# DLRM tower: eighth table moved to the one-hot path, first table load split and spread over two DMA queues, weight loads issued last

A Trainium2 kernel in raw Bass, reviewed for correctness before it was run.

## The reference

~~~python
import numpy as np
import jax
import jax.numpy as jnp
def _softmax(x, axis=-1):
    return jax.nn.softmax(x, axis=axis)
def _gelu(x):
    return jax.nn.gelu(x, approximate=True)
def _silu(x):
    return jax.nn.silu(x)
def _sigmoid(x):
    return jax.nn.sigmoid(x)
def _layernorm(x, axis=-1, eps=1e-05):
    m = jnp.mean(x, axis=axis, keepdims=True)
    v = jnp.var(x, axis=axis, keepdims=True)
    return (x - m) / jnp.sqrt(v + eps)
def _scatter_add(tgt, idx, src, axis=0):
    return tgt.at[idx].add(src)
def _segment_sum(src, seg, n):
    return jax.ops.segment_sum(src, seg, n)
kernel_name = 'mk_dlrm_tower_d1_rec_r8_1bae0b'
def setup_inputs(seed: int=0):
    np.random.seed(seed)
    _w = jnp.asarray
    def _rec_inputs():
        import jax
        import jax.numpy as jnp
        _tk = jax.random.key(seed)
        ids = jnp.stack([jax.random.randint(jax.random.fold_in(_tk, 200 + f), (512,), 0, v, jnp.int32) for f, v in enumerate([1250, 125000, 12500, 1000, 12500, 12500, 1000, 1250, 1000, 1250, 12500, 1250, 12500, 1000, 12500, 12500, 1000, 12500, 12500, 1000, 1000, 1000, 1000, 1000, 1000, 1000])], axis=1)
        tbl_0 = 0.05 * jax.random.normal(jax.random.fold_in(_tk, 500 + 0), (1250, 128), jnp.float32)
        tbl_1 = 0.05 * jax.random.normal(jax.random.fold_in(_tk, 500 + 1), (125000, 128), jnp.float32)
        tbl_2 = 0.05 * jax.random.normal(jax.random.fold_in(_tk, 500 + 2), (12500, 128), jnp.float32)
        tbl_3 = 0.05 * jax.random.normal(jax.random.fold_in(_tk, 500 + 3), (1000, 128), jnp.float32)
        tbl_4 = 0.05 * jax.random.normal(jax.random.fold_in(_tk, 500 + 4), (12500, 128), jnp.float32)
        tbl_5 = 0.05 * jax.random.normal(jax.random.fold_in(_tk, 500 + 5), (12500, 128), jnp.float32)
        tbl_6 = 0.05 * jax.random.normal(jax.random.fold_in(_tk, 500 + 6), (1000, 128), jnp.float32)
        tbl_7 = 0.05 * jax.random.normal(jax.random.fold_in(_tk, 500 + 7), (1250, 128), jnp.float32)
        tbl_8 = 0.05 * jax.random.normal(jax.random.fold_in(_tk, 500 + 8), (1000, 128), jnp.float32)
        tbl_9 = 0.05 * jax.random.normal(jax.random.fold_in(_tk, 500 + 9), (1250, 128), jnp.float32)
        tbl_10 = 0.05 * jax.random.normal(jax.random.fold_in(_tk, 500 + 10), (12500, 128), jnp.float32)
        tbl_11 = 0.05 * jax.random.normal(jax.random.fold_in(_tk, 500 + 11), (1250, 128), jnp.float32)
        tbl_12 = 0.05 * jax.random.normal(jax.random.fold_in(_tk, 500 + 12), (12500, 128), jnp.float32)
        tbl_13 = 0.05 * jax.random.normal(jax.random.fold_in(_tk, 500 + 13), (1000, 128), jnp.float32)
        tbl_14 = 0.05 * jax.random.normal(jax.random.fold_in(_tk, 500 + 14), (12500, 128), jnp.float32)
        tbl_15 = 0.05 * jax.random.normal(jax.random.fold_in(_tk, 500 + 15), (12500, 128), jnp.float32)
        tbl_16 = 0.05 * jax.random.normal(jax.random.fold_in(_tk, 500 + 16), (1000, 128), jnp.float32)
        tbl_17 = 0.05 * jax.random.normal(jax.random.fold_in(_tk, 500 + 17), (12500, 128), jnp.float32)
        tbl_18 = 0.05 * jax.random.normal(jax.random.fold_in(_tk, 500 + 18), (12500, 128), jnp.float32)
        tbl_19 = 0.05 * jax.random.normal(jax.random.fold_in(_tk, 500 + 19), (1000, 128), jnp.float32)
        tbl_20 = 0.05 * jax.random.normal(jax.random.fold_in(_tk, 500 + 20), (1000, 128), jnp.float32)
        tbl_21 = 0.05 * jax.random.normal(jax.random.fold_in(_tk, 500 + 21), (1000, 128), jnp.float32)
        tbl_22 = 0.05 * jax.random.normal(jax.random.fold_in(_tk, 500 + 22), (1000, 128), jnp.float32)
        tbl_23 = 0.05 * jax.random.normal(jax.random.fold_in(_tk, 500 + 23), (1000, 128), jnp.float32)
        tbl_24 = 0.05 * jax.random.normal(jax.random.fold_in(_tk, 500 + 24), (1000, 128), jnp.float32)
        tbl_25 = 0.05 * jax.random.normal(jax.random.fold_in(_tk, 500 + 25), (1000, 128), jnp.float32)
        _rk = jax.random.fold_in(_tk, 7)
        r_dense_features = -0.000520686 + 1.00062 * jax.random.normal(jax.random.fold_in(_rk, 101), (512, 128), jnp.float32)
        W_top1 = 0.0405887 * jax.random.normal(jax.random.fold_in(_tk, 801), (607, 512), jnp.float32)
        W_top2 = 0.0441942 * jax.random.normal(jax.random.fold_in(_tk, 802), (512, 256), jnp.float32)
        W_top3 = 0.0625 * jax.random.normal(jax.random.fold_in(_tk, 803), (256, 1), jnp.float32)
        b_top1 = jnp.zeros((512,), jnp.float32)
        b_top2 = jnp.zeros((256,), jnp.float32)
        return (r_dense_features, ids, tbl_0, tbl_1, tbl_2, tbl_3, tbl_4, tbl_5, tbl_6, tbl_7, tbl_8, tbl_9, tbl_10, tbl_11, tbl_12, tbl_13, tbl_14, tbl_15, tbl_16, tbl_17, tbl_18, tbl_19, tbl_20, tbl_21, tbl_22, tbl_23, tbl_24, tbl_25, W_top1, b_top1, W_top2, b_top2, W_top3)
    r_dense_features, ids, tbl_0, tbl_1, tbl_2, tbl_3, tbl_4, tbl_5, tbl_6, tbl_7, tbl_8, tbl_9, tbl_10, tbl_11, tbl_12, tbl_13, tbl_14, tbl_15, tbl_16, tbl_17, tbl_18, tbl_19, tbl_20, tbl_21, tbl_22, tbl_23, tbl_24, tbl_25, W_top1, b_top1, W_top2, b_top2, W_top3 = _rec_inputs()
    def _L0_rec_setup():
        import jax, jax.numpy as jnp
        import numpy as np
        F = 26
        B, D = (2048, 128)
        _IU0, _IU1 = np.triu_indices(F + 1, k=1)
        _IU0 = jnp.asarray(_IU0)
        _IU1 = jnp.asarray(_IU1)
        key = jax.random.key(seed)
        k1, k2 = jax.random.split(key)
        dense_features = jax.random.normal(k1, (B, D), dtype=jnp.float32)
        sparse_features = jax.random.normal(k2, (B, F, D), dtype=jnp.float32)
        return {'dense_features': dense_features, 'sparse_features': sparse_features}
    _L0_rec_all = _L0_rec_setup()
    _L0_rec_in = {k: v for k, v in _L0_rec_all.items() if k in ()}
    del _L0_rec_all
    return {'r_dense_features': r_dense_features, 'ids': ids, 'tbl_0': tbl_0, 'tbl_1': tbl_1, 'tbl_2': tbl_2, 'tbl_3': tbl_3, 'tbl_4': tbl_4, 'tbl_5': tbl_5, 'tbl_6': tbl_6, 'tbl_7': tbl_7, 'tbl_8': tbl_8, 'tbl_9': tbl_9, 'tbl_10': tbl_10, 'tbl_11': tbl_11, 'tbl_12': tbl_12, 'tbl_13': tbl_13, 'tbl_14': tbl_14, 'tbl_15': tbl_15, 'tbl_16': tbl_16, 'tbl_17': tbl_17, 'tbl_18': tbl_18, 'tbl_19': tbl_19, 'tbl_20': tbl_20, 'tbl_21': tbl_21, 'tbl_22': tbl_22, 'tbl_23': tbl_23, 'tbl_24': tbl_24, 'tbl_25': tbl_25, 'W_top1': W_top1, 'b_top1': b_top1, 'W_top2': W_top2, 'b_top2': b_top2, 'W_top3': W_top3}
def reference(r_dense_features, ids, tbl_0, tbl_1, tbl_2, tbl_3, tbl_4, tbl_5, tbl_6, tbl_7, tbl_8, tbl_9, tbl_10, tbl_11, tbl_12, tbl_13, tbl_14, tbl_15, tbl_16, tbl_17, tbl_18, tbl_19, tbl_20, tbl_21, tbl_22, tbl_23, tbl_24, tbl_25, W_top1, b_top1, W_top2, b_top2, W_top3):
    import jax
    import jax.numpy as jnp
    def _L0_rec_ref(dense_features, sparse_features):
        import jax, jax.numpy as jnp
        import numpy as np
        F = 26
        B, D = (2048, 128)
        _IU0, _IU1 = np.triu_indices(F + 1, k=1)
        _IU0 = jnp.asarray(_IU0)
        _IU1 = jnp.asarray(_IU1)
        combined = jnp.concatenate([dense_features[:, None, :], sparse_features], axis=1)
        interactions = jnp.einsum('bfd,bgd->bfg', combined, combined)
        interactions_flat = interactions[:, _IU0, _IU1]
        return jnp.concatenate([dense_features, interactions_flat], axis=1)
    e = jnp.stack([tbl_0[ids[:, 0]], tbl_1[ids[:, 1]], tbl_2[ids[:, 2]], tbl_3[ids[:, 3]], tbl_4[ids[:, 4]], tbl_5[ids[:, 5]], tbl_6[ids[:, 6]], tbl_7[ids[:, 7]], tbl_8[ids[:, 8]], tbl_9[ids[:, 9]], tbl_10[ids[:, 10]], tbl_11[ids[:, 11]], tbl_12[ids[:, 12]], tbl_13[ids[:, 13]], tbl_14[ids[:, 14]], tbl_15[ids[:, 15]], tbl_16[ids[:, 16]], tbl_17[ids[:, 17]], tbl_18[ids[:, 18]], tbl_19[ids[:, 19]], tbl_20[ids[:, 20]], tbl_21[ids[:, 21]], tbl_22[ids[:, 22]], tbl_23[ids[:, 23]], tbl_24[ids[:, 24]], tbl_25[ids[:, 25]]], axis=1)
    z = _L0_rec_ref(r_dense_features, e)
    z = z.reshape(z.shape[0], -1)
    h = jnp.concatenate([z, r_dense_features], axis=1)
    h = jnp.maximum(h @ W_top1 + b_top1, 0.0)
    h = jnp.maximum(h @ W_top2 + b_top2, 0.0)
    y = h @ W_top3
    return y
_drawn_inputs = setup_inputs
def setup_inputs(seed=0):
    import zlib
    import numpy as np
    out = dict(_drawn_inputs(seed))
    spreads = {'b_top1': (0.0, 0.1), 'b_top2': (0.0, 0.1)}
    factors = {}
    for name, (base, spread) in spreads.items():
        noise = np.random.default_rng([zlib.crc32(name.encode()), seed]).standard_normal(out[name].shape)
        drawn = base * np.exp(spread * noise) if base else spread * noise
        out[name] = jnp.asarray(drawn.astype(out[name].dtype))
    for name, factor in factors.items():
        out[name] = (out[name] * factor).astype(out[name].dtype)
    return out
~~~

## The kernel before

This version passed the check below.

~~~python
import numpy as np
import concourse.bass as bass
from concourse import mybir
from contextlib import ExitStack
F32 = mybir.dt.float32
F32R = mybir.dt.float32r
I32 = mybir.dt.int32
ALU = mybir.AluOpType
ACT = mybir.ActivationFunctionType
B, D, NT = 512, 128, 26
ROWS = [1250, 125000, 12500, 1000, 12500, 12500, 1000, 1250, 1000, 1250, 12500, 1250, 12500, 1000,
        12500, 12500, 1000, 12500, 12500, 1000, 1000, 1000, 1000, 1000, 1000, 1000]
N_ONEHOT = 7
SMALL = [f for f in range(NT) if ROWS[f] == 1000]
ONEHOT = SMALL[len(SMALL) - N_ONEHOT:]
GATHERED = [f for f in range(NT) if f not in ONEHOT]
NG = len(GATHERED)
F = NT + 1
SLOTS = [0] + [f + 1 for f in GATHERED + ONEHOT]
TILES = B // 128
CHUNK = 4
CHUNKS = [(c, min(c + CHUNK, NG + 1)) for c in range(0, NG + 1, CHUNK)]
NC_T = len(CHUNKS)
R = 8
GRP = 32
FP = F - 1
PW = 4 * FP
BANKS = GRP // 4
BLOCKS = [(g, n, g + n - 1) for g, n in [(1, 2)] + [(g, 4) for g in range(3, 23, 4)] + [(23, 2), (25, 2)]]
ZOFF = [sum(n * w for _, n, w in BLOCKS[:i]) for i in range(len(BLOCKS) + 1)]
ZC = -(-ZOFF[-1] // 128)
H1, H2 = 512, 256
N1, N2 = H1 // 128, H2 // 128
def schedule():
    steps, q = [], 0
    for i in range(N_ONEHOT):
        steps.append(("onehot", i))
        if i > 0:
            steps.append(("chunk", q))
            q += 1
    for t in range(TILES):
        while q < NC_T * (t + 1):
            steps.append(("chunk", q))
            q += 1
        rest = [[] for _ in range(BANKS)]
        if t:
            half = len(BLOCKS) // 4
            rest = [[("turn", t - 1, k) for k in range(half * i, half * (i + 1))] for i in range(4)]
            rest += [[(s, t - 1)] for s in ("fold", "top1", "top2", "top3")]
        for b in range(BANKS):
            steps.append(("gram", t, b))
            steps += rest[b]
            if t < TILES - 1 and b in (1, 2, 4, 5, 6) and q < NC_T * (t + 2):
                steps.append(("chunk", q))
                q += 1
    steps += [("turn", TILES - 1, k) for k in range(len(BLOCKS))]
    return steps + [(s, TILES - 1) for s in ("fold", "top1", "top2", "top3")]
STEPS = schedule()
FLIPS = {step: n + 1 for n, step in enumerate(x for x in STEPS if x[0] in ("chunk", "fold"))}
XG_RING = 10
OH_RING = 16
TAB_RING = 3
def build(nc, tables, onehot_tables, gather_ids, onehot_ids, dense, w1z, w1d, w2, w3, b1, b2, out):
    with ExitStack() as ctx:
        def sb(name, shape, dt=F32):
            return ctx.enter_context(nc.sbuf_tensor(name, shape, dt))
        def bank(name):
            return ctx.enter_context(nc.psum_tensor(name, [128, 512], F32))
        def sem(name):
            return ctx.enter_context(nc.semaphore(name))
        xT = sb("xT", [128, TILES, GRP, F, 4])
        tab = sb("tab", [128, TAB_RING, R, D])
        tab_ids = sb("tab_ids", [128, TAB_RING, B], I32)
        th = sb("th", [128, 2, R, D], F32R)
        tl = sb("tl", [128, 2, R, D], F32R)
        oh = sb("oh", [128, OH_RING, B], F32R)
        xg = sb("xg", [128, XG_RING, CHUNK, D])
        dn = sb("dn", [128, TILES, D])
        gids = sb("gids", [128, TILES * NG], I32)
        gram_sb = sb("gram_sb", [PW, 2, 4 * FP, GRP])
        z = sb("z", [128, 128 * ZC])
        zT = sb("zT", [128, ZC, 128])
        w1z_sb = sb("w1z_sb", [128, ZC, H1])
        w1d_sb = sb("w1d_sb", [128, 2, H1])
        w2_sb = sb("w2_sb", [128, N1, H2])
        small = sb("small", [128, N2 + N1 + N2])
        w3_sb, b1_sb, b2_sb = small[:, 0:N2], small[:, N2:N2 + N1], small[:, N2 + N1:]
        h1 = sb("h1", [128, N1, 128])
        h2 = sb("h2", [128, N2, 128])
        ident = sb("ident", [128, 128])
        rowno = sb("rowno", [128, R])
        rowneg = sb("rowneg", [128, 1])
        y = sb("y", [1, B])
        wide = [bank(f"wide{i}") for i in range(4)]
        flip = [bank(f"flip{i}") for i in range(2)]
        prod = [bank(f"prod{i}") for i in range(2)]
        gids_in, dense_in, w1_in, w2_in, small_in = map(sem, ("gids_in", "dense_in", "w1_in", "w2_in", "small_in"))
        tab_in = [sem(f"tab_in{i}") for i in range(TAB_RING)]
        xg_in = [sem(f"xg_in{i}") for i in range(XG_RING)]
        ident_zero, ident_ready, rowno_ready = sem("ident_zero"), sem("ident_ready"), sem("rowno_ready")
        rowneg_ready = sem("rowneg_ready")
        th_ready, tl_ready = sem("th_ready"), sem("tl_ready")
        oh_dve, oh_act, distance = sem("oh_dve"), sem("oh_act"), sem("distance")
        oh_used, oh_out = sem("oh_used"), sem("oh_out")
        flipped, flip_out = sem("flipped"), sem("flip_out")
        prod_done, prod_out_act, prod_out_dve = sem("prod_done"), sem("prod_out_act"), sem("prod_out_dve")
        turned, z_act, z_dve = sem("turned"), sem("z_act"), sem("z_dve")
        wd_ready = sem("wd_ready")
        top1_done, h1_act, h1_dve = sem("top1_done"), sem("h1_act"), sem("h1_dve")
        top2_done, h2_act, h2_dve = sem("top2_done"), sem("h2_act"), sem("h2_dve")
        top3_done, y_ready, y_out = sem("top3_done"), sem("y_ready"), sem("y_out")
        def gathers_through(q):
            return sum(CHUNKS[k % NC_T][1] - max(CHUNKS[k % NC_T][0], 1) for k in range(q % XG_RING, q + 1, XG_RING))
        def quadrant_copy(copy, k, s):
            g0, n, w = BLOCKS[k]
            rows = slice(32 * s, 32 * s + 32)
            return copy(z[rows, ZOFF[k]:ZOFF[k + 1]].rearrange("p (g f) -> p g f", f=w),
                        wide[k % 4][rows, 0:128 * n].rearrange("p (g c) -> p g c", c=128)[:, :, s:4 * w:4])
        block = ctx.enter_context(nc.Block())
        @block.sync
        def _(sp):
            def load_table(i):
                if i >= TAB_RING:
                    sp.wait_ge(tl_ready, i - TAB_RING + 4)
                    sp.wait_ge(oh_dve, (R - 1) * (i - TAB_RING + 1))
                    sp.wait_ge(oh_act, i - TAB_RING + 1)
                sp.dma_start(tab_ids[:, i % TAB_RING, :],
                             onehot_ids[i:i + 1, :].to_broadcast((128, B))).then_inc(tab_in[i % TAB_RING], 16)
                sp.dma_start(tab[:, i % TAB_RING, :, :], onehot_tables[i]).then_inc(tab_in[i % TAB_RING], 16)
            sp.dma_start(gids[:, :], gather_ids).then_inc(gids_in, 16)
            load_table(0)
            load_table(1)
            sp.dma_start(dn[:, :, :], dense).then_inc(dense_in, 16)
            load_table(2)
            sp.dma_start(w1d_sb[:, :, :], w1d).then_inc(w1_in, 16)
            for i in range(TAB_RING, N_ONEHOT):
                load_table(i)
                if i == TAB_RING:
                    sp.dma_start(w1z_sb[:, :, :], w1z).then_inc(w1_in, 16)
                    sp.dma_start(w2_sb[:, :, :], w2).then_inc(w2_in, 16)
                    sp.dma_start(w3_sb, w3).then_inc(small_in, 16)
                    sp.dma_start(b1_sb, b1).then_inc(small_in, 16)
                    sp.dma_start(b2_sb, b2).then_inc(small_in, 16)
            sp.wait_ge(y_ready, TILES)
            sp.dma_start(out, y[:, :]).then_inc(y_out, 16)
            sp.wait_ge(y_out, 16)
        @block.gpsimd
        def _(pool):
            nc.gpsimd.iota(rowno[:, :], [[1, R]], base=0, channel_multiplier=R,
                           allow_small_or_imprecise_dtypes=True).then_inc(rowno_ready, 1)
            nc.gpsimd.memset(ident[:, :], 0.0).then_inc(ident_zero, 1)
            pool.wait_ge(ident_zero, 1)
            nc.gpsimd.affine_select(out=ident[:, :], in_=ident[:, :], compare_op=ALU.not_equal, fill=1.0, base=0,
                                    pattern=[[-1, 128]], channel_multiplier=1).then_inc(ident_ready, 1)
            pool.wait_ge(gids_in, 16)
            for q in range(TILES * NC_T):
                t, (lo, hi) = q // NC_T, CHUNKS[q % NC_T]
                if q >= XG_RING:
                    pool.wait_ge(flipped, FLIPS["chunk", q - XG_RING])
                for s in range(max(lo, 1), hi):
                    n = t * NG + s - 1
                    pool.indirect_dma_start(xg[:, q % XG_RING, s - lo, :], None, tables[s - 1],
                                            bass.IndirectOffsetOnAxis(ap=gids[:, n:n + 1], axis=0)
                                            ).then_inc(xg_in[q % XG_RING], 16)
        @block.scalar
        def _(act):
            def table_hi(i):
                act.wait_ge(tab_in[i % TAB_RING], 32 * (i // TAB_RING + 1))
                if i >= 2:
                    act.wait_ge(oh_used, R * (i - 1))
                for r in range(0, R, R if i else R // 4):
                    part = slice(r, r + (R if i else R // 4))
                    nc.scalar.copy(th[:, i % 2, part, :], tab[:, i % TAB_RING, part, :]).then_inc(th_ready, 1)
            def last_onehot(i):
                n = R * i + R - 1
                if n >= OH_RING:
                    act.wait_ge(oh_used, n - OH_RING + 1)
                nc.scalar.activation(oh[:, n % OH_RING, :], tab_ids[:, i % TAB_RING, :], ACT.Abs,
                                     bias=rowneg[:, :]).then_inc(distance, 1)
                act.wait_ge(distance, i + 1)
                nc.scalar.activation(oh[:, n % OH_RING, :], oh[:, n % OH_RING, :].bitcast(F32), ACT.Relu,
                                     bias=1.0, scale=-1.0).then_inc(oh_act, 1)
            act.wait_ge(rowno_ready, 1)
            nc.scalar.mul(rowneg[:, :], rowno[:, R - 1:R], -1.0).then_inc(rowneg_ready, 1)
            table_hi(0)
            act.wait_ge(rowneg_ready, 1)
            last_onehot(0)
            for step in STEPS:
                kind, t = step[0], step[1]
                if kind == "onehot":
                    if t + 1 < N_ONEHOT:
                        table_hi(t + 1)
                        last_onehot(t + 1)
                    act.wait_ge(oh_used, R * (t + 1))
                    nc.scalar.copy(xT[:, :, :, NG + 1 + t, :].rearrange("p t j s -> p (t j) s"),
                                   wide[t % 4][:, 0:B].rearrange("p (j s) -> p j s", s=4)).then_inc(oh_out, 1)
                elif kind == "chunk":
                    tile, (lo, hi) = t // NC_T, CHUNKS[t % NC_T]
                    act.wait_ge(flipped, FLIPS[step])
                    nc.scalar.copy(xT[:, tile, :, lo:hi, :].rearrange("p j f s -> p f j s"),
                                   flip[FLIPS[step] % 2][:, 0:128 * (hi - lo)].rearrange("p (f j s) -> p f j s", j=GRP, s=4)
                                   ).then_inc(flip_out, 1)
                elif kind == "gram" and step[2] % 2:
                    b = step[2]
                    act.wait_ge(prod_done, BANKS * t + b + 1)
                    if t >= 2:
                        act.wait_ge(turned, len(BLOCKS) * (t - 1))
                    nc.scalar.copy(gram_sb[:, t % 2, :, 4 * b:4 * b + 4],
                                   prod[b % 2][0:PW, 0:4 * PW].rearrange("p (j c) -> p c j", j=4)
                                   ).then_inc(prod_out_act, 1)
                elif kind == "turn":
                    k = step[2]
                    act.wait_ge(turned, len(BLOCKS) * t + k + 1)
                    if t:
                        act.wait_ge(flipped, FLIPS["fold", t - 1])
                    quadrant_copy(nc.scalar.copy, k, 0)
                    quadrant_copy(nc.scalar.copy, k, 1).then_inc(z_act, 1)
                elif kind == "fold":
                    act.wait_ge(flipped, FLIPS[step])
                    nc.scalar.copy(zT[:, :, :],
                                   flip[FLIPS[step] % 2][:, 0:128 * ZC].rearrange("p (c b) -> p c b", b=128)
                                   ).then_inc(flip_out, 1)
                elif kind == "top1":
                    if t == 0:
                        act.wait_ge(small_in, 48)
                    for n in range(0, N1, 2):
                        act.wait_ge(top1_done, N1 * t + n + 1)
                        nc.scalar.activation(h1[:, n, :], wide[n][:, 0:128], ACT.Relu,
                                             bias=b1_sb[:, n:n + 1]).then_inc(h1_act, 1)
                elif kind == "top2":
                    act.wait_ge(top2_done, N2 * t + 1)
                    nc.scalar.activation(h2[:, 0, :], wide[0][:, 0:128], ACT.Relu, bias=b2_sb[:, 0:1]
                                         ).then_inc(h2_act, 1)
                elif kind == "top3":
                    act.wait_ge(top3_done, t + 1)
                    nc.scalar.copy(y[:, 128 * t:128 * t + 128], wide[2][0:1, 0:128]).then_inc(y_ready, 1)
        @block.vector
        def _(dve):
            def table_lo(i, part):
                nc.vector.tensor_tensor(tl[:, i % 2, part, :], tab[:, i % TAB_RING, part, :],
                                        th[:, i % 2, part, :].bitcast(F32), ALU.subtract).then_inc(tl_ready, 1)
            def onehot_columns(i, j):
                n = R * i + j
                if n >= OH_RING:
                    dve.wait_ge(oh_used, n - OH_RING + 1)
                nc.vector.tensor_scalar(oh[:, n % OH_RING, :], tab_ids[:, i % TAB_RING, :], rowno[:, j:j + 1],
                                        None, ALU.is_equal).then_inc(oh_dve, 1)
            def build_onehot(i):
                dve.wait_ge(th_ready, i + 4)
                if i >= 2:
                    dve.wait_ge(oh_used, R * (i - 1))
                table_lo(i, slice(0, R))
                for j in range(R - 1):
                    onehot_columns(i, j)
            dve.wait_ge(rowno_ready, 1)
            dve.wait_ge(tab_in[0], 32)
            for part in range(4):
                for j in range(R // 4 * part, min(R // 4 * (part + 1), R - 1)):
                    onehot_columns(0, j)
                dve.wait_ge(th_ready, part + 1)
                table_lo(0, slice(R // 4 * part, R // 4 * (part + 1)))
            for step in STEPS:
                kind, t = step[0], step[1]
                if kind == "onehot":
                    if t + 1 < N_ONEHOT:
                        build_onehot(t + 1)
                    else:
                        dve.wait_ge(w1_in, 32)
                        nc.vector.tensor_tensor(w1d_sb[:, 0, :], w1d_sb[:, 0, :], w1d_sb[:, 1, :], ALU.add
                                                ).then_inc(wd_ready, 1)
                elif kind == "gram" and step[2] % 2 == 0:
                    b = step[2]
                    dve.wait_ge(prod_done, BANKS * t + b + 1)
                    if t >= 2:
                        dve.wait_ge(turned, len(BLOCKS) * (t - 1))
                    nc.vector.tensor_copy(gram_sb[:, t % 2, :, 4 * b:4 * b + 4],
                                          prod[b % 2][0:PW, 0:4 * PW].rearrange("p (j c) -> p c j", j=4)
                                          ).then_inc(prod_out_dve, 1)
                elif kind == "turn":
                    k = step[2]
                    dve.wait_ge(turned, len(BLOCKS) * t + k + 1)
                    if t:
                        dve.wait_ge(flipped, FLIPS["fold", t - 1])
                    quadrant_copy(nc.vector.tensor_copy, k, 2)
                    quadrant_copy(nc.vector.tensor_copy, k, 3).then_inc(z_dve, 1)
                elif kind == "top1":
                    if t == 0:
                        dve.wait_ge(small_in, 48)
                    for n in range(1, N1, 2):
                        dve.wait_ge(top1_done, N1 * t + n + 1)
                        nc.vector.tensor_scalar(h1[:, n, :], wide[n][:, 0:128], b1_sb[:, n:n + 1], 0.0,
                                                ALU.add, ALU.max).then_inc(h1_dve, 1)
                elif kind == "top2":
                    dve.wait_ge(top2_done, N2 * t + 2)
                    nc.vector.tensor_scalar(h2[:, 1, :], wide[1][:, 0:128], b2_sb[:, 1:2], 0.0,
                                            ALU.add, ALU.max).then_inc(h2_dve, 1)
        @block.tensor
        def _(pe):
            pe.wait_ge(ident_ready, 1)
            for step in STEPS:
                kind, t = step[0], step[1]
                if kind == "onehot":
                    if t:
                        pe.wait_ge(tl_ready, t + 4)
                    if t >= 4:
                        pe.wait_ge(oh_out, t - 3)
                    acc = wide[t % 4][:, 0:B]
                    for j in range(R):
                        n = R * t + j
                        if t == 0:
                            pe.wait_ge(tl_ready, j // (R // 4) + 1)
                        if j < R - 1:
                            pe.wait_ge(oh_dve, (R - 1) * t + j + 1)
                        else:
                            pe.wait_ge(oh_act, t + 1)
                        nc.tensor.matmul(acc, th[:, t % 2, j, :], oh[:, n % OH_RING, :], start=(j == 0), stop=False)
                        nc.tensor.matmul(acc, tl[:, t % 2, j, :], oh[:, n % OH_RING, :], start=False,
                                         stop=(j == R - 1)).then_inc(oh_used, 1)
                elif kind == "chunk":
                    tile, (lo, hi) = t // NC_T, CHUNKS[t % NC_T]
                    pe.wait_ge(xg_in[t % XG_RING], 16 * gathers_through(t))
                    if t == 0:
                        pe.wait_ge(dense_in, 16)
                    if FLIPS[step] > 2:
                        pe.wait_ge(flip_out, FLIPS[step] - 2)
                    for s in range(lo, hi):
                        src = dn[:, tile, :] if s == 0 else xg[:, t % XG_RING, s - lo, :]
                        last = nc.tensor.transpose(flip[FLIPS[step] % 2][:, 128 * (s - lo):128 * (s - lo) + 128], src,
                                                   ident[:, :])
                    last.then_inc(flipped, 1)
                elif kind == "gram":
                    b = step[2]
                    if b == 0:
                        pe.wait_ge(flip_out, FLIPS["chunk", NC_T * (t + 1) - 1])
                        pe.wait_ge(oh_out, N_ONEHOT)
                    if BANKS * t + b >= 2:
                        pe.wait_ge(prod_out_act if b % 2 else prod_out_dve, (BANKS * t + b) // 2)
                    for j in range(4 * b, 4 * b + 4):
                        last = nc.tensor.matmul(prod[b % 2][0:PW, PW * (j % 4):PW * (j % 4) + PW],
                                                xT[:, t, j, 0:FP, :].rearrange("p f s -> p (f s)"),
                                                xT[:, t, j, 1:F, :].rearrange("p f s -> p (f s)"),
                                                start=True, stop=True)
                    last.then_inc(prod_done, 1)
                elif kind == "turn":
                    k = step[2]
                    n0 = len(BLOCKS) * t + k
                    if k == 0 and t:
                        pe.wait_ge(y_ready, t)
                    if k == 0:
                        pe.wait_ge(prod_out_act, BANKS // 2 * (t + 1))
                        pe.wait_ge(prod_out_dve, BANKS // 2 * (t + 1))
                    if n0 >= 4:
                        pe.wait_ge(z_act, n0 - 3)
                        pe.wait_ge(z_dve, n0 - 3)
                    g0, n, w = BLOCKS[k]
                    rows = max(4 * w, 68)
                    for g in range(n):
                        col = 4 * (g0 + g - 1)
                        last = nc.tensor.transpose(
                            wide[k % 4][:, 128 * g:128 * g + rows],
                            gram_sb[0:rows, t % 2, col:col + 4, :].rearrange("p s j -> p (s j)"),
                            ident[0:rows, 0:rows])
                    last.then_inc(turned, 1)
                elif kind == "fold":
                    pe.wait_ge(z_act, len(BLOCKS) * (t + 1))
                    pe.wait_ge(z_dve, len(BLOCKS) * (t + 1))
                    pe.wait_ge(flip_out, FLIPS[step] - 2)
                    for c in range(ZC):
                        last = nc.tensor.transpose(flip[FLIPS[step] % 2][:, 128 * c:128 * c + 128],
                                                   z[:, 128 * c:128 * c + 128], ident[:, :])
                    last.then_inc(flipped, 1)
                elif kind == "top1":
                    if t == 0:
                        pe.wait_ge(w1_in, 32)
                        pe.wait_ge(wd_ready, 1)
                    for n in range(N1):
                        nc.tensor.matmul(wide[n][:, 0:128], w1d_sb[:, 0, 128 * n:128 * n + 128],
                                         xT[:, t, :, 0, :].rearrange("p j s -> p s j"), start=True, stop=False)
                    pe.wait_ge(flip_out, FLIPS["fold", t])
                    for n in range(N1):
                        for c in range(ZC):
                            last = nc.tensor.matmul(wide[n][:, 0:128], w1z_sb[:, c, 128 * n:128 * n + 128],
                                                    zT[:, c, :], start=False, stop=(c == ZC - 1))
                        last.then_inc(top1_done, 1)
                elif kind == "top2":
                    pe.wait_ge(h1_act, N1 // 2 * (t + 1))
                    pe.wait_ge(h1_dve, N1 // 2 * (t + 1))
                    if t == 0:
                        pe.wait_ge(w2_in, 16)
                    for m in range(N2):
                        for n in range(N1):
                            last = nc.tensor.matmul(wide[m][:, 0:128], w2_sb[:, n, 128 * m:128 * m + 128],
                                                    h1[:, n, :], start=(n == 0), stop=(n == N1 - 1))
                        last.then_inc(top2_done, 1)
                elif kind == "top3":
                    if t == 0:
                        pe.wait_ge(small_in, 48)
                    for m in range(N2):
                        pe.wait_ge(h2_dve if m else h2_act, t + 1)
                        last = nc.tensor.matmul(wide[2][0:1, 0:128], w3_sb[:, m:m + 1], h2[:, m, :],
                                                start=(m == 0), stop=(m == N2 - 1))
                    last.then_inc(top3_done, 1)
def pair_rows():
    i0, i1 = np.triu_indices(F, k=1)
    row = {(a, b): D + n for n, (a, b) in enumerate(zip(i0.tolist(), i1.tolist()))}
    rows = []
    for g0, n, w in BLOCKS:
        for g in range(g0, g0 + n):
            for f in range(w):
                pair = (min(SLOTS[g], SLOTS[f]), max(SLOTS[g], SLOTS[f]))
                rows.append(row[pair] if f < g else -1)
    return np.array(rows + [-1] * (128 * ZC - len(rows)))
def kernel(**inputs):
    import concourse.bacc as _bacc
    from concourse import mybir as _mybir
    from concourse.bass_utils import run_bass_kernel_spmd as _run
    a = {n: np.asarray(v) for n, v in inputs.items()}
    ids = a["ids"].reshape(TILES, 4, GRP, NT).transpose(0, 2, 1, 3).reshape(TILES, 128, NT)
    dense = a["r_dense_features"].reshape(TILES, 4, GRP, D).transpose(2, 1, 0, 3).reshape(128, TILES, D)
    one = np.zeros((N_ONEHOT, 128 * R, D), np.float32)
    for i, f in enumerate(ONEHOT):
        one[i, :ROWS[f]] = a[f"tbl_{f}"]
    W1 = a["W_top1"]
    rows = pair_rows()
    w1z = np.zeros((128 * ZC, H1), np.float32)
    w1z[rows >= 0] = W1[rows[rows >= 0]]
    arrays = {f"table_{f}": a[f"tbl_{f}"] for f in GATHERED}
    arrays["onehot_tables"] = one.reshape(N_ONEHOT, 128, R * D)
    arrays["gather_ids"] = ids[:, :, GATHERED].transpose(1, 0, 2).reshape(128, TILES * NG)
    arrays["onehot_ids"] = ids[:, :, ONEHOT].transpose(2, 0, 1).reshape(N_ONEHOT, B)
    arrays["dense"] = dense
    arrays["w1z"] = w1z.reshape(ZC, 128, H1).transpose(1, 0, 2)
    arrays["w1d"] = np.stack([W1[:D], W1[-D:]], axis=1)
    arrays["w2"] = a["W_top2"].reshape(N1, 128, H2).transpose(1, 0, 2)
    arrays["w3"] = a["W_top3"].reshape(N2, 128).T
    arrays["b1"] = a["b_top1"].reshape(N1, 128).T
    arrays["b2"] = a["b_top2"].reshape(N2, 128).T
    arrays = {n: np.ascontiguousarray(v) for n, v in arrays.items()}
    nc = _bacc.Bacc("TRN2", target_bir_lowering=False, num_devices=1)
    ap = {n: nc.dram_tensor(n, v.shape, _mybir.dt.from_np(v.dtype), kind="ExternalInput").ap()
          for n, v in arrays.items()}
    out = nc.dram_tensor("out", (1, B), _mybir.dt.float32, kind="ExternalOutput").ap()
    build(nc, [ap[f"table_{f}"] for f in GATHERED], *(ap[n] for n in (
        "onehot_tables", "gather_ids", "onehot_ids", "dense", "w1z", "w1d", "w2", "w3", "b1", "b2")), out)
    r = _run(nc, [arrays], core_ids=[0])
    return r.results[0]["out"].reshape(B, 1)
~~~

## The change

One more 1000-row embedding table moves from indirect gathers to the one-hot matmul path, so GpSimd issues fewer gathers. The start is shortened: table 0 arrives in two halves with a semaphore each, while its ids and the gather ids are loaded from the ScalarE queue in parallel. The MLP weights, which are needed late, are issued after all one-hot tables so that they do not delay them. Table 0 no longer counts on `tab_in[0]`, and `tab_count` gives the adjusted totals.

~~~diff
--- before.py
+++ after.py
@@ -9,9 +9,9 @@
 ACT = mybir.ActivationFunctionType
 B, D, NT = 512, 128, 26
 ROWS = [1250, 125000, 12500, 1000, 12500, 12500, 1000, 1250, 1000, 1250, 12500, 1250, 12500, 1000,
         12500, 12500, 1000, 12500, 12500, 1000, 1000, 1000, 1000, 1000, 1000, 1000]
-N_ONEHOT = 7
+N_ONEHOT = 8
 SMALL = [f for f in range(NT) if ROWS[f] == 1000]
 ONEHOT = SMALL[len(SMALL) - N_ONEHOT:]
 GATHERED = [f for f in range(NT) if f not in ONEHOT]
 NG = len(GATHERED)
@@ -94,8 +94,9 @@
         wide = [bank(f"wide{i}") for i in range(4)]
         flip = [bank(f"flip{i}") for i in range(2)]
         prod = [bank(f"prod{i}") for i in range(2)]
         gids_in, dense_in, w1_in, w2_in, small_in = map(sem, ("gids_in", "dense_in", "w1_in", "w2_in", "small_in"))
+        first_in, first_ids_in = [sem(f"first_in{i}") for i in range(2)], sem("first_ids_in")
         tab_in = [sem(f"tab_in{i}") for i in range(TAB_RING)]
         xg_in = [sem(f"xg_in{i}") for i in range(XG_RING)]
         ident_zero, ident_ready, rowno_ready = sem("ident_zero"), sem("ident_ready"), sem("rowno_ready")
         rowneg_ready = sem("rowneg_ready")
@@ -108,8 +109,10 @@
         wd_ready = sem("wd_ready")
         top1_done, h1_act, h1_dve = sem("top1_done"), sem("h1_act"), sem("h1_dve")
         top2_done, h2_act, h2_dve = sem("top2_done"), sem("h2_act"), sem("h2_dve")
         top3_done, y_ready, y_out = sem("top3_done"), sem("y_ready"), sem("y_out")
+        def tab_count(i):
+            return 32 * (i // TAB_RING + (i % TAB_RING > 0))
         def gathers_through(q):
             return sum(CHUNKS[k % NC_T][1] - max(CHUNKS[k % NC_T][0], 1) for k in range(q % XG_RING, q + 1, XG_RING))
         def quadrant_copy(copy, k, s):
             g0, n, w = BLOCKS[k]
@@ -126,22 +129,22 @@
                     sp.wait_ge(oh_act, i - TAB_RING + 1)
                 sp.dma_start(tab_ids[:, i % TAB_RING, :],
                              onehot_ids[i:i + 1, :].to_broadcast((128, B))).then_inc(tab_in[i % TAB_RING], 16)
                 sp.dma_start(tab[:, i % TAB_RING, :, :], onehot_tables[i]).then_inc(tab_in[i % TAB_RING], 16)
-            sp.dma_start(gids[:, :], gather_ids).then_inc(gids_in, 16)
-            load_table(0)
+            for half in range(2):
+                rows = slice(R // 2 * half, R // 2 * (half + 1))
+                sp.dma_start(tab[:, 0, rows, :], onehot_tables[0][:, rows, :]).then_inc(first_in[half], 16)
             load_table(1)
             sp.dma_start(dn[:, :, :], dense).then_inc(dense_in, 16)
             load_table(2)
-            sp.dma_start(w1d_sb[:, :, :], w1d).then_inc(w1_in, 16)
             for i in range(TAB_RING, N_ONEHOT):
                 load_table(i)
-                if i == TAB_RING:
-                    sp.dma_start(w1z_sb[:, :, :], w1z).then_inc(w1_in, 16)
-                    sp.dma_start(w2_sb[:, :, :], w2).then_inc(w2_in, 16)
-                    sp.dma_start(w3_sb, w3).then_inc(small_in, 16)
-                    sp.dma_start(b1_sb, b1).then_inc(small_in, 16)
-                    sp.dma_start(b2_sb, b2).then_inc(small_in, 16)
+            sp.dma_start(w1d_sb[:, :, :], w1d).then_inc(w1_in, 16)
+            sp.dma_start(w1z_sb[:, :, :], w1z).then_inc(w1_in, 16)
+            sp.dma_start(w2_sb[:, :, :], w2).then_inc(w2_in, 16)
+            sp.dma_start(w3_sb, w3).then_inc(small_in, 16)
+            sp.dma_start(b1_sb, b1).then_inc(small_in, 16)
+            sp.dma_start(b2_sb, b2).then_inc(small_in, 16)
             sp.wait_ge(y_ready, TILES)
             sp.dma_start(out, y[:, :]).then_inc(y_out, 16)
             sp.wait_ge(y_out, 16)
         @block.gpsimd
@@ -164,13 +167,16 @@
                                             ).then_inc(xg_in[q % XG_RING], 16)
         @block.scalar
         def _(act):
             def table_hi(i):
-                act.wait_ge(tab_in[i % TAB_RING], 32 * (i // TAB_RING + 1))
+                if i:
+                    act.wait_ge(tab_in[i % TAB_RING], tab_count(i))
                 if i >= 2:
                     act.wait_ge(oh_used, R * (i - 1))
                 for r in range(0, R, R if i else R // 4):
                     part = slice(r, r + (R if i else R // 4))
+                    if i == 0:
+                        act.wait_ge(first_in[r // (R // 2)], 16)
                     nc.scalar.copy(th[:, i % 2, part, :], tab[:, i % TAB_RING, part, :]).then_inc(th_ready, 1)
             def last_onehot(i):
                 n = R * i + R - 1
                 if n >= OH_RING:
@@ -179,12 +185,15 @@
                                      bias=rowneg[:, :]).then_inc(distance, 1)
                 act.wait_ge(distance, i + 1)
                 nc.scalar.activation(oh[:, n % OH_RING, :], oh[:, n % OH_RING, :].bitcast(F32), ACT.Relu,
                                      bias=1.0, scale=-1.0).then_inc(oh_act, 1)
+            act.dma_start(tab_ids[:, 0, :], onehot_ids[0:1, :].to_broadcast((128, B))).then_inc(first_ids_in, 16)
+            act.dma_start(gids[:, :], gather_ids).then_inc(gids_in, 16)
             act.wait_ge(rowno_ready, 1)
             nc.scalar.mul(rowneg[:, :], rowno[:, R - 1:R], -1.0).then_inc(rowneg_ready, 1)
             table_hi(0)
             act.wait_ge(rowneg_ready, 1)
+            act.wait_ge(first_ids_in, 16)
             last_onehot(0)
             for step in STEPS:
                 kind, t = step[0], step[1]
                 if kind == "onehot":
@@ -252,9 +261,9 @@
                 table_lo(i, slice(0, R))
                 for j in range(R - 1):
                     onehot_columns(i, j)
             dve.wait_ge(rowno_ready, 1)
-            dve.wait_ge(tab_in[0], 32)
+            dve.wait_ge(first_ids_in, 16)
             for part in range(4):
                 for j in range(R // 4 * part, min(R // 4 * (part + 1), R - 1)):
                     onehot_columns(0, j)
                 dve.wait_ge(th_ready, part + 1)
@@ -424,9 +433,9 @@
     rows = pair_rows()
     w1z = np.zeros((128 * ZC, H1), np.float32)
     w1z[rows >= 0] = W1[rows[rows >= 0]]
     arrays = {f"table_{f}": a[f"tbl_{f}"] for f in GATHERED}
-    arrays["onehot_tables"] = one.reshape(N_ONEHOT, 128, R * D)
+    arrays["onehot_tables"] = one.reshape(N_ONEHOT, 128, R, D)
     arrays["gather_ids"] = ids[:, :, GATHERED].transpose(1, 0, 2).reshape(128, TILES * NG)
     arrays["onehot_ids"] = ids[:, :, ONEHOT].transpose(2, 0, 1).reshape(N_ONEHOT, B)
     arrays["dense"] = dense
     arrays["w1z"] = w1z.reshape(ZC, 128, H1).transpose(1, 0, 2)
~~~

## The check

The check is the build for the chip, then a run in the instruction-level simulator with its race detector on. The run must end, and the outputs must be finite and agree with the reference within bounds. The ways it can end:

A. it passes
B. a data race: two accesses to the same memory (SBUF, PSUM or DRAM) that nothing orders, a PSUM bank conflict among them
C. a semaphore race: a wait that different increments can meet, or an increment or clear that is not ordered with a wait and can change what the wait sees
D. deadlock or hang: instructions wait on each other for ever, whether the build finds the cycle, the simulator stops, or the run times out
E. NaN or inf turns up in an output or on the way
F. wrong values: finite, but they differ from the reference by more than the check allows
G. a read of memory that was never written or still holds another tile's data, or an access out of bounds
H. the build refuses the kernel: no space, an operand or instruction that the hardware rules do not allow, or a check of the builder such as low-precision accumulation
I. the chip stops the program with an error

## The review, before the run

**Table ring counts (riskiest).** Table 0 no longer increments `tab_in[0]`. Each `load_table` call adds 32.
- Slot 0 gets tables 3 and 6, for totals of 32 and 64. `tab_count(3)` = 32·(1+0) = 32 and `tab_count(6)` = 64.
- Slot 1 gets tables 1, 4 and 7, for 32, 64 and 96. `tab_count` gives 32, 64 and 32·(2+1) = 96.
- Slot 2 gets tables 2 and 5, for 32 and 64, which also match.

Each wait asks for everything issued so far on that semaphore. The next load into the slot is held by `sp.wait_ge(oh_act, i - TAB_RING + 1)`, which follows ACT's wait, so later increments cannot meet an earlier wait.

**Table 0 readers.** `table_hi(0)` waits on `first_in[r // (R // 2)]` for r = 0, 2, 4, 6, giving indices 0, 0, 1, 1. These match the halves, rows 0–3 and 4–7. DVE's `table_lo(0, ...)` reads `tab` after `th_ready`, which ACT posts after that wait. The ids have two direct readers. DVE has `dve.wait_ge(first_ids_in, 16)` before its columns, and ACT has the same wait before `last_onehot(0)`.

**Overwriting slot 0.** `load_table(3)` waits for `tl_ready` ≥ 4, `oh_dve` ≥ 7 and `oh_act` ≥ 1. These follow all reads of table 0 and its ids, and transitively the completion of the three first DMAs, including the one on the ACT queue. WAR and WAW are both closed.

**Gather ids.** The load moved to the ACT queue, and `pool.wait_ge(gids_in, 16)` still guards the only reader.

**Weights.** `w1d` and `w1z` now follow `load_table(7)`. That load needs `tl_ready` ≥ 8, `oh_dve` ≥ 35 and `oh_act` ≥ 5, all from tables 0–4. DVE first waits for `w1_in` at the step `("onehot", 7)`, after building table 7, so there is no cycle. The totals of 32, 16 and 48 are unchanged.

**N_ONEHOT = 8.** `ONEHOT` is 16 and 19–25, and NG = 18. The chunks are (0,4), (4,8), (8,12), (12,16), (16,19), so NC_T stays 5. The last chunk has three slots. `gathers_through` counts 3 for it, the transposes fill 384 columns, and the ACT copy reads `128 * (hi - lo)` = 384. Gathered slots end at 18 and one-hot slots are 19–26, which fits F = 27.

**Schedule.** Seven chunks now sit among the one-hot steps, then 7, 8 and 9 in tile 0's grams, then five each for tiles 1 and 2. That is 20 in total. The order of chunks and folds in `FLIPS` is unchanged, so flip parity holds. Chunks 0–9 need no ring wait. Chunk 10's gathers wait on chunk 0, whose flip depends on nothing later.

**PSUM.** `wide[t % 4]` is reused under `pe.wait_ge(oh_out, t - 3)`. Gram waits for `oh_out` ≥ 8 before turns reuse the banks. `prod` is untouched.

**One-hot ring.** For n ≥ 16 both writers wait for `oh_used` ≥ n − 15. `th` and `tl` reuse waits for 8·(i−1). ACT at step t needs only PE work through table t, whose operands already exist, so there is no deadlock.

**Layouts.** `one.reshape(N_ONEHOT, 128, R, D)` keeps row 8p + r, matching `rowno`. Both the half loads and the whole loads have equal shapes. `pair_rows` follows `SLOTS`, and the host id layouts follow `GATHERED` and `ONEHOT`.

**Uninitialised reads.** The z blocks sum to 384 = 3·128, so `z` is fully written. Padded table rows are zeros.

**Space and rules.** SBUF is about 191 KiB per partition and `gids` shrinks. The Trainium skill's SBUF page gives about 208 KiB usable. There are about 50 semaphores. The skill's DMA page allows plain copies from ACT's hardware queue, and neither new ACT DMA casts.

**Numerics.** Table 16 uses the same hi/lo float32r split as the other seven one-hot tables.

The place that deserves the least trust is the shifted `tab_in[0]` count together with table 0's separate semaphores. The numbers close it.

A 93%, B 2%, C 1%, D 1%, E 0.5%, F 1%, G 0.5%, H 1%, I 0%.

Forecast: A.

## The result

The version passed the check.

## Which parts matter

Each of these was run through the same check:

- the change without its part at lines 130 to 143 (from `sp.dma_start(gids[:, :], gather_ids).then_inc(gids_in, 16)`) of the kernel before: failed with a data race ("RaceCondition: Single-core race (core 0) / WRITE(tab_ids) without proper synchronization with prior op WRITE(tab_ids) that updates first_ids_in to 16, but this WRITE only waited on first_ids_in >= 0. Both are SDMA packets (numbered per (queue, engine) ring, over the whole run, in the order their producers registered them): prior is packets on HWDGE queue of Activation (qActDynamicHW) engines 0,1,2,3,4,5,6,7,8,9,10,11,12,13,14,15 (#0 on engine 0); current is packets on HWDGE queue of SP (qSPDynamicHW) engines 0,1,2,3,4,5,6,7,8,9,10,11,12,13,14,15 (#1 on e")
- the change without its part at lines 168 to 173 (from `act.wait_ge(tab_in[i % TAB_RING], 32 * (i // TAB_RING + 1))`) of the kernel before: deadlocked ("DeadlockException: Deadlock detected! / simulate(): machine quiescent with 21 timeline(s) still parked — deadlock: /   core 0 I-212: parked on SemWait { wait: SyncWait { sync_type: semaphore, id: 132, ant_name: Some("flipped"), wait_mode: sem_ge_imm, wait_value: Some(1), wait_reg: None }, receive_overhead_ns: 8 }")
- the change without its part at lines 183 to 187 (from `act.wait_ge(rowno_ready, 1)`) of the kernel before: read memory that it had not written, or went out of bounds ("RuntimeError: Attempt to read data for sbuf tensor tab_ids (id: 8) accessed memory that's uninitialized")

## Why

The version passed, and three runs each with one part left out failed in three different ways. Those parts are needed together.

**Table 0's ids have exactly one writer.** `act.dma_start(tab_ids[:, 0, :], ...)` writes slot 0 and posts `first_ids_in`. Both readers wait for 16 of it: DVE with `dve.wait_ge(first_ids_in, 16)`, ACT with `act.wait_ge(first_ids_in, 16)` before `last_onehot(0)`. The next writer of the slot is SP's `load_table(3)`. It waits for `oh_dve` ≥ 7 and `oh_act` ≥ 1, which are posted only after those waits.

With the SP part left out, the old `load_table(0)` stays and SP also writes the slot. The run then reported two unordered writes of `tab_ids`. The detector therefore does look at this pair of queues, and the full version gives it nothing to report.

With the ACT part left out, nobody writes the ids. The run stopped on a read of uninitialised `tab_ids`. In that variant ACT's own wait is gone as well, so `last_onehot(0)` reads the slot unguarded.

**Table 0's rows no longer count on `tab_in[0]`.** Each copy in `table_hi(0)` waits on `first_in[r // (R // 2)]`; r = 0, 2, 4, 6 selects halves 0, 0, 1, 1. DVE reads the rows only after `th_ready`.

The run with the `table_hi` part left out deadlocked, and the code gives the order:
- ACT reaches `table_hi(0)` before its step loop, and the old line there asks for `tab_in[0]` ≥ 32.
- The first increment of `tab_in[0]` is in SP's `load_table(3)`, behind a wait for `tl_ready` ≥ 4.
- DVE posts `tl_ready` for table 0 only after `th_ready`, which ACT posts after its wait.

So ACT waits for SP, SP for DVE, and DVE for ACT. The printed wait, `flipped` ≥ 1, fits GpSimd's wait at q = 10 on `FLIPS["chunk", 0]` = 1. That is a downstream victim; the message does not name the engine.

**Later tables.** `tab_count` asks for 32 and 64 on slot 0 (tables 3, 6), 32, 64 and 96 on slot 1 (tables 1, 4, 7), and 32 and 64 on slot 2 (tables 2, 5). These equal the increments issued. Keeping the old formula only for i = 3 would ask for 64. The second 32 comes from table 6, whose load needs `tl_ready` ≥ 7, that is, table 3's own `tl`. That would also lock up (not run).

**Weights at the end.** They follow `load_table(7)`, which needs `tl_ready` ≥ 8, `oh_dve` ≥ 35 and `oh_act` ≥ 5. All three come from tables 0 to 4. DVE first waits for `w1_in` after building table 7, so no cycle closes.

**Eight one-hot tables.** NG is 18 and `CHUNKS` still has five entries, so `NC_T`, the 20 chunks and the parity of `FLIPS` hold. The short last chunk is followed through `hi - lo` and `gathers_through`.

**Not settled.** The second left-out run fails already at table 0, so it does not test `tab_count` at i = 3 to 7 alone. No run isolates the DVE wait, the order of the weight loads, the fourth dimension of `onehot_tables` or `N_ONEHOT`. For those, the pass and the counting are the evidence.

## On a chip

The pass does not show whether the split load, the second queue and the eighth one-hot table save time: by the Trainium skill's page "DMA: Bandwidth & Descriptors", DMAs from SP and ACT run on the same 16 engines, so a second issuer saves only issue time. The new loads are ordered by full semaphore counts and not by queue order, which the code shows; no chip run is shown.

## The review in hindsight

The forecast was right. The deciding step was to list increments and waits per ring slot: "Slot 0 gets tables 3 and 6, for totals of 32 and 64", with `tab_count` worked out for each table. The review paired this with the check that the readers of table 0 wait on `first_in` or `first_ids_in`, or, for DVE's `table_lo(0, ...)`, on `th_ready`, which ACT posts after its `first_in` wait.

The runs with a part left out failed at the places it ranked first: the `tab_in[0]` count, and slot 0's ids with their writer and readers. Its step "Overwriting slot 0" named the chain that orders ACT's load before `load_table(3)`, and the pass agrees with it. No real flaw stands out.

## What to carry to other kernels

When one load leaves a shared ring semaphore for its own, recount every later wait on the ring semaphore and check that every reader of that load is ordered behind the new one, directly or through another engine's semaphore. A wait left on the old count can depend on a later load that itself waits for this reader, and the kernel deadlocks, as one run here did. When a load moves to another engine's queue, check that the old issue is gone, that the new one is present, and that the next writer of the buffer is ordered behind it and behind its readers by semaphores.
